# A change to a kernel

A Trainium2 kernel in Tile for eight cores. Each change is traced through the code before it is run; then its result is given, and at the end why.

## The inputs

From the reference program:

~~~python
kernel_name = 'mk_decoder_preln_d1_seqx_r2_f0b5b6'
~~~

The reference program's inputs, by name, type and shape, before any split over the cores:

~~~text
x: bfloat16 [2, 2048, 512]
ctx_1024: bfloat16 [2, 77, 512]
L0_attn_W_q: bfloat16 [512, 512]
L0_attn_W_k: bfloat16 [512, 512]
L0_attn_W_v: bfloat16 [512, 512]
L0_attn_W_o: bfloat16 [512, 512]
L0_ffn_weights: bfloat16 [512, 512]
L0_ffn_scale: bfloat16 [512]
L0_ffn_bias: bfloat16 [512]
~~~

## The kernel

This version passes the check below.

~~~python
import ml_dtypes
import numpy as np
import concourse.bass as bass
from concourse import mybir
B, S, D, H, DK, FC = 2, 2048, 512, 16, 32, 77
EPS = 1e-5
GELU_A = 0.044715
GELU_C = 1.5957691216057308
RC = 4.25
NPT = 18
NQ = 256
XCH = ((0, 0, 512), (1, 0, 512), (2, 0, 512), (3, 0, 256), (3, 256, 256))
OWNER = {0: (0, 0), 1: (0, 256), 2: (1, 0), 3: (1, 256), 4: (2, 0), 5: (2, 256), 6: (3, 0), 7: (4, 0)}
LAST = len(XCH) - 1
BLOCKS = [(0, (0, 1)), (1, (0, 1)), (0, (2,)), (1, (2,)), (0, (3,)), (1, (3,)), (2, (0, 1, 2, 3)), (3, (0, 1, 2, 3))]
BLOCKS += [(c, (4, 5)) for c in range(4)] + [(c, (6, 7)) for c in range(4)] + [(c, tuple(range(8))) for c in range(4, 8)]
def input_shard_spec():
    heads = (("core_b", "hbm"), None)
    return {
        "x": ("core_a", None, None),
        "ctx_1024": ("core_a", None, None),
        "L0_attn_W_q": heads,
        "L0_attn_W_k": heads,
        "L0_attn_W_v": heads,
    }
def _tables():
    inv = 1.0 / 10000.0 ** (np.arange(0, DK, 2, dtype=np.float32) / DK)
    ang = np.arange(S, dtype=np.float32)[None, :] * inv[:, None].astype(np.float32)
    cos = np.repeat(np.cos(ang), 2, axis=0)
    sin = np.repeat(np.sin(ang), 2, axis=0)
    sin[0::2] *= -1.0
    t = np.stack([np.tile(cos, (4, 1)), np.tile(sin, (4, 1))], axis=1)
    t = t.reshape(128, 2, 4, 512).transpose(2, 0, 1, 3)
    return np.ascontiguousarray(t).astype(np.float16)
class Clock:
    LAT = 0.2
    def __init__(self):
        self.t = {"pe": 0.0, "act": 0.0, "dve": 0.0, "pool": 0.0}
        self.mode = None
    def op(self, eng, cost, ready=0.0):
        start = max(self.t[eng], ready + self.LAT)
        self.t[eng] = start + cost
        return self.t[eng]
    def pe(self, cols, mode, ready=0.0):
        start = max(self.t["pe"] + (0.11 if mode != self.mode else 0.0), ready + self.LAT)
        self.mode = mode
        self.t["pe"] = start + cols / 1950.0
        return self.t["pe"]
def kernel(tc, ins, outs):
    nc = tc.nc
    bf, f32, f16, i32 = mybir.dt.bfloat16, mybir.dt.float32, mybir.dt.float16, mybir.dt.int32
    AF, ALU, ET = mybir.ActivationFunctionType, mybir.AluOpType, mybir.EngineType
    x, ctx = ins["x"], ins["ctx_1024"]
    out = outs[0]
    group = [list(range(8))]
    ck = Clock()
    rope_d = nc.inline_tensor(_tables(), name="rope_tables")
    cst = np.zeros((128, 256), np.float32)
    cst[:, :128] = np.eye(128)
    cst[np.arange(128), 128 + (np.arange(128) ^ 1)] = 1.0
    cst_d = nc.inline_tensor(cst.astype(ml_dtypes.bfloat16), name="const_mats")
    pid_pe = nc.tensor.partition_id()
    pid_sp = nc.sync.partition_id()
    slot0 = nc.tensor.snap((pid_pe // 4) * 4)
    tok0 = nc.sync.snap((pid_sp % 4) * 128)
    tok0s = nc.sync.snap((pid_sp % 4) * 64)
    with (
        tc.manual_schedule(engines={ET.PE, ET.Activation, ET.DVE, ET.Pool, ET.SP}),
        tc.sbuf_pool(name="const", bufs=1) as cp,
        tc.sbuf_pool(name="xin", bufs=2) as xp,
        tc.sbuf_pool(name="work", bufs=2) as wp,
        tc.sbuf_pool(name="once", bufs=1) as w1,
        tc.sbuf_pool(name="big", bufs=4) as bp,
        tc.sbuf_pool(name="od", bufs=4) as odp,
        tc.sbuf_pool(name="pt", bufs=NPT // 2) as pp,
        tc.psum_pool(name="ops", bufs=1) as ops,
        tc.psum_pool(name="mps", bufs=2) as mps,
    ):
        sps_pool = tc.psum_pool(name="sps", bufs=1)
        sps = sps_pool.__enter__()
        V_, A_, G_, T_ = nc.vector, nc.scalar, nc.gpsimd, nc.tensor
        xg = [bp.tile([128, 4, 512], bf, name="xg") for grp in range(4)]
        rope = [cp.tile([128, 2, 512], f16, name=f"rope{grp}") for grp in range(4)]
        cmat = cp.tile([128, 256], bf, name="cmat")
        ident, pswap = cmat[:, 0:128], cmat[:, 128:256]
        wraw = {nm: cp.tile([128, 512], bf, name=f"w{nm}") for nm in ("q", "k", "v")}
        A_.preload_act_table_set("natural_log_exp_and_others")
        def load_w(nm):
            nc.sync.dma_start(out=wraw[nm][:], in_=ins[f"L0_attn_W_{nm}"][:, :])
        for n in range(4):
            nc.sync.dma_start(out=xg[0][:, n, :], in_=x[0, n * 128 : (n + 1) * 128, :])
            if n == 0:
                nc.sync.dma_start(out=cmat[:], in_=cst_d[:, :])
        load_w("q")
        load_w("k")
        nc.sync.dma_start(out=rope[0][:], in_=rope_d[0])
        load_w("v")
        for grp in range(1, 4):
            nc.sync.dma_start(
                out=xg[grp][:],
                in_=x[0, grp * 512 : (grp + 1) * 512, :].rearrange("(n p) d -> p n d", p=128),
            )
            nc.sync.dma_start(out=rope[grp][:], in_=rope_d[grp])
        wo_raw = cp.tile([128, 4, 512], bf, name="wo_raw")
        nc.sync.dma_start(out=wo_raw[:], in_=ins["L0_attn_W_o"][:, :].rearrange("(n p) d -> p n d", p=128))
        wf_raw = cp.tile([128, 4, 512], bf, name="wf_raw")
        nc.sync.dma_start(out=wf_raw[:], in_=ins["L0_ffn_weights"][:, :].rearrange("(n p) d -> p n d", p=128))
        ctx_sb = cp.tile([FC, 512], bf, name="ctx_sb")
        nc.sync.dma_start(out=ctx_sb[:], in_=ctx[0, :, :])
        fscale = cp.tile([128, 4], bf, name="fscale")
        with nc.allow_non_contiguous_dma("small per-row scale"):
            nc.sync.dma_start(out=fscale[:], in_=ins["L0_ffn_scale"][:].rearrange("(n p) -> p n", p=128))
        biasb = cp.tile([128, 512], bf, name="biasb")
        nc.sync.dma_start(out=biasb[:], in_=ins["L0_ffn_bias"][:].unsqueeze(0).to_broadcast([128, 512]))
        xown = []
        for j, (grp, qo, nq) in enumerate(XCH):
            n = nq // 4
            t = cp.tile([n, 512], bf, name=f"xown{j}")
            off = tok0 if n == 128 else tok0s
            nc.sync.dma_start(out=t[:], in_=x[0, bass.ds(off + grp * 512 + qo, n), :])
            xown.append(t)
        dummy = cp.tile([128, 512], bf, name="dummy")
        V_.memset(dummy[:], 0.5)
        epsc = cp.tile([128, 1], f32, name="epsc")
        V_.memset(epsc[:], EPS)
        ones = cp.tile([128, 32], bf, name="ones")
        V_.memset(ones[:], 1.0)
        neghalf = cp.tile([128, 4], f32, name="neghalf")
        G_.memset(neghalf[:], -0.5)
        wtile = ops.tile([128, 2, NQ], f32, name="O")
        def warm(n):
            for _ in range(n):
                T_.matmul(wtile[:].rearrange("p a b -> p (a b)"), dummy[:, 0:128], dummy[:], start=True, stop=True)
        warm(8)
        xT = [cp.tile([128, 4, 512], bf, name=f"xT{grp}") for grp in range(4)]
        KT = [cp.tile([128, 512], bf, name=f"K{g}") for g in range(4)]
        QT = [cp.tile([128, 512], bf, name=f"Q{g}") for g in range(4)]
        V = [cp.tile([128, 4, 128], bf, name=f"V{grp}") for grp in range(4)]
        mv = [cp.tile([128, 4, 2], f32, name=f"mv{grp}") for grp in range(4)]
        nb = [cp.tile([128, 4], f32, name=f"nb{grp}") for grp in range(4)]
        rs = [cp.tile([128, 4], f32, name=f"rs{grp}") for grp in range(4)]
        def stats(grp, lo, hi):
            st = wp.tile([128, 2, 6], f32, name="st")
            for n in range(lo, hi):
                V_.bn_stats(st[:, n - lo, :], xg[grp][:, n, :])
            for n in range(lo, hi):
                V_.bn_aggr(mv[grp][:, n, :], st[:, n - lo, :])
        wT = {}
        def score_tile(three):
            return sps.tile([128, 3, 512], f32, name="s3") if three else sps.tile([128, 2, 512], f32, name="s2")
        def wtrans(nm):
            ps = score_tile(nm == "q")
            v = ps[:, 0:2, :].rearrange("p a b -> p (a b)").rearrange("p (d n) -> p d n", n=256)
            for dt in range(4):
                T_.matmul(v[:, dt, :], wraw[nm][:, dt * 128 : (dt + 1) * 128], cmat[:], start=True, stop=True)
            wT[nm] = cp.tile([128, 4, 256], bf, name=f"wT{nm}")
            return v, wT[nm]
        def ln_exp(grp, lo, hi):
            lv = wp.tile([128, 4], f32, name="lv")
            A_.activation(lv[:, lo:hi], mv[grp][:, lo:hi, 1], AF.Ln, bias=epsc[:, 0:1])
            A_.activation(rs[grp][:, lo:hi], lv[:, lo:hi], AF.Exp, scale=-0.5)
        xh = {}
        st23 = cp.tile([128, 2, 6], f32, name="st23")
        def normalise_x(eng, grp, n):
            t = wp.tile([128, 512], bf, name=f"xh{n % 2}")
            if eng is V_:
                V_.tensor_scalar(t[:], xg[grp][:, n, :], mv[grp][:, n, 0:1], rs[grp][:, n : n + 1], ALU.subtract, ALU.mult)
            else:
                G_.tensor_scalar(t[:], xg[grp][:, n, :], rs[grp][:, n : n + 1], nb[grp][:, n : n + 1], ALU.mult, ALU.add)
            xh[grp, n] = t
        def neg_mean_rstd(grp, lo, hi):
            G_.tensor_tensor(out=nb[grp][:, lo:hi], in0=mv[grp][:, lo:hi, 0], in1=rs[grp][:, lo:hi], op=ALU.mult)
            G_.tensor_scalar(nb[grp][:, lo:hi], nb[grp][:, lo:hi], -1.0, 0.0, ALU.mult, ALU.add)
        def group_rstd(grp, lo, hi):
            ve = wp.tile([128, 4], f32, name="ve")
            G_.tensor_scalar(ve[:, lo:hi], mv[grp][:, lo:hi, 1], 1.0, EPS, ALU.mult, ALU.add)
            G_.tensor_tensor(out=rs[grp][:, lo:hi], in0=ve[:, lo:hi], in1=neghalf[:, lo:hi], op=ALU.pow)
            neg_mean_rstd(grp, lo, hi)
        def rope_add(grp, t, dst, sl):
            r = wp.tile([128, 2, 256], bf, name="tt")
            V_.tensor_tensor(out=r[:], in0=t, in1=rope[grp][:, :, sl], op=ALU.mult)
            V_.tensor_tensor(out=dst[:, sl], in0=r[:, 0, :], in1=r[:, 1, :], op=ALU.add)
        def project(nm, t, grp, sl):
            for half in range(2):
                for dt in range(4):
                    T_.matmul(t[:, half, :], wT[nm][:, dt, half * 128 : half * 128 + 128], xT[grp][:, dt, sl], start=dt == 0, stop=dt == 3)
        def bank(t, i):
            return t[:, i, :].rearrange("p (a b) -> p a b", a=2)
        ha, hb = slice(0, 256), slice(256, 512)
        stats(0, 0, 2)
        ln_exp(0, 0, 2)
        psq, tq = wtrans("q")
        V_.bn_stats(st23[:, 0, :], xg[0][:, 2, :])
        normalise_x(V_, 0, 0)
        normalise_x(V_, 0, 1)
        A_.activation(tq[:], psq, AF.Copy)
        x01 = mps.tile([128, 2, 4, 128], bf, name="m")
        for n in range(2):
            for dt in range(4):
                T_.transpose(x01[:, n, dt, :], xh[0, n][:, dt * 128 : (dt + 1) * 128], ident)
        psk, tk = wtrans("k")
        A_.activation(tk[:], psk, AF.Copy)
        warm(3)
        V_.bn_stats(st23[:, 1, :], xg[0][:, 3, :])
        for n in range(2):
            V_.bn_aggr(mv[0][:, 2 + n, :], st23[:, n, :])
        group_rstd(0, 2, 4)
        for n in range(2):
            V_.tensor_copy(xT[0][:, :, n * 128 : (n + 1) * 128], x01[:, n, :, :])
        t2 = score_tile(True)
        t3 = score_tile(False)
        project("q", bank(t2, 0), 0, ha)
        normalise_x(V_, 0, 2)
        normalise_x(V_, 0, 3)
        rope_add(0, bank(t2, 0), QT[0], ha)
        project("k", bank(t3, 0), 0, ha)
        x23 = mps.tile([128, 2, 4, 128], bf, name="m")
        for n in range(2):
            for dt in range(4):
                T_.transpose(x23[:, n, dt, :], xh[0, 2 + n][:, dt * 128 : (dt + 1) * 128], ident)
        A_.activation(xT[0][:, :, 256:512].rearrange("p d (n t) -> p n d t", n=2), x23[:], AF.Copy)
        rope_add(0, bank(t3, 0), KT[0], ha)
        stats(1, 0, 2)
        group_rstd(1, 0, 2)
        ck.t.update(pe=0.0, act=0.0, dve=1.5, pool=1.5)
        k_ready = [0.0] + [1e9] * 7
        q_ready = [0.0] + [1e9] * 7
        v_ready = [1e9] * 8
        s_ready = [0.0, 0.0, 2.5] + [1e9] * 5
        psum = {"free": 0.0, "last": 0.0}
        def released(e):
            psum["free"], psum["last"] = psum["last"], e
            return e
        def evac(cost, e):
            return released(ck.op("dve", cost, e))
        def rotary_q(grp):
            p1 = mps.tile([128, 512], f32, name="m")
            for dt in range(4):
                if dt == 2:
                    yield 0.0, 1024, "hold"
                T_.matmul(p1[:], wT["q"][:, dt, 0:128], xT[grp][:, dt, :], start=dt == 0, stop=dt == 3)
                e = ck.pe(512, "f")
            ps = wp.tile([128, 512], bf, name="p1s")
            V_.tensor_copy(ps[:], p1[:])
            e = evac(0.65, e)
            t1 = wp.tile([128, 512], bf, name="t1")
            V_.tensor_tensor(out=t1[:], in0=ps[:], in1=rope[grp][:, 0, :], op=ALU.mult)
            ck.op("dve", 0.4)
            yield e, 512
            p2 = mps.tile([128, 512], f32, name="m")
            T_.matmul(p2[:], pswap, ps[:], start=True, stop=True)
            e = ck.pe(512, "f", e)
            t2 = wp.tile([128, 512], bf, name="t2")
            V_.tensor_tensor(out=t2[:], in0=p2[:], in1=rope[grp][:, 1, :], op=ALU.mult)
            e = evac(0.65, e)
            V_.tensor_tensor(out=QT[grp][:], in0=t1[:], in1=t2[:], op=ALU.add)
            e = ck.op("dve", 0.45)
            q_ready[2 * grp] = q_ready[2 * grp + 1] = e
        def v_half(hg):
            grp, o = hg // 2, 2 * (hg % 2)
            yield 0.0, 512
            ps = mps.tile([128, 2, 128], f32, name="m")
            for n in range(2):
                if n:
                    yield 0.0, 512, "hold"
                for dt in range(4):
                    T_.matmul(ps[:, n, :], xT[grp][:, dt, (o + n) * 128 : (o + n + 1) * 128], wT["v"][:, dt, :], start=dt == 0, stop=dt == 3)
                e = ck.pe(512, "f")
            V_.tensor_copy(V[grp][:, o : o + 2, :], ps[:])
            v_ready[hg] = evac(0.4, e)
        def rstd_of(hg):
            grp, o = hg // 2, 2 * (hg % 2)
            stats(grp, o, o + 2)
            group_rstd(grp, o, o + 2)
            s_ready[hg] = ck.op("pool", 1.3, ck.op("dve", 1.4))
        def normalised(hg, eng):
            grp, o = hg // 2, 2 * (hg % 2)
            for n in range(o, o + 2):
                normalise_x(eng, grp, n)
                e = ck.op("dve", 0.35, s_ready[hg]) if eng is V_ else ck.op("pool", 0.75, s_ready[hg])
            return e
        def turned(hg, e):
            grp, o = hg // 2, 2 * (hg % 2)
            yield e, 512
            ps = mps.tile([128, 4, 256], bf, name="m")
            for n in range(2):
                if n:
                    yield e, 512, "hold"
                for dt in range(4):
                    T_.transpose(ps[:, dt, n * 128 : (n + 1) * 128], xh[grp, o + n][:, dt * 128 : (dt + 1) * 128], ident)
                e2 = ck.pe(512, "f", e)
            V_.tensor_copy(xT[grp][:, :, o * 128 : o * 128 + 256], ps[:])
            x_ready[hg] = evac(0.65, e2)
        def rotated(nm, hg, pool):
            grp, o = hg // 2, 2 * (hg % 2)
            sl = slice(o * 128, o * 128 + 256)
            dst = KT[grp] if nm == "k" else QT[grp]
            if pool is mps:
                yield x_ready[hg], 1024
            else:
                yield x_ready[hg], 1024, "hold"
            pk = pool.tile([128, 2, 256], f32, name="m" if pool is mps else "O")
            for half in range(2):
                if half:
                    yield 0.0, 1024, "hold"
                for dt in range(4):
                    T_.matmul(pk[:, half, :], wT[nm][:, dt, half * 128 : half * 128 + 128], xT[grp][:, dt, sl], start=dt == 0, stop=dt == 3)
                e = ck.pe(1024, "f", x_ready[hg])
            rope_add(grp, pk[:], dst, sl)
            e = ck.op("dve", 0.65, e)
            if pool is mps:
                released(e)
            (k_ready if nm == "k" else q_ready)[hg] = ck.op("dve", 0.3)
        def keys(hg):
            yield from rotated("k", hg, mps)
        x_ready = [0.0] * 8
        def first_task():
            yield 0.3, 1024
            pk = mps.tile([128, 2, 256], f32, name="m")
            project("k", pk, 0, hb)
            e = ck.pe(2048, "f")
            rope_add(0, pk[:], KT[0], hb)
            evac(0.65, e)
            k_ready[1] = ck.op("dve", 0.3, e)
            e2 = normalised(2, G_)
            yield 0.3, 1024, "hold"
            pq = ops.tile([128, 2, NQ], f32, name="O")
            project("q", pq, 0, hb)
            e = ck.pe(2048, "f")
            rope_add(0, pq[:], QT[0], hb)
            q_ready[1] = ck.op("dve", 0.95, e)
            rstd_of(3)
            yield from turned(2, e2)
            n3 = normalised(3, G_)
            yield from rotated("k", 2, ops)
            yield from turned(3, n3)
            yield from rotated("k", 3, ops)
            rstd_of(4)
            yield from rotated("q", 2, mps)
            n4 = normalised(4, G_)
            yield from rotated("q", 3, ops)
            yield 0.0, 512
            ps = mps.tile([128, 4, 128], bf, name="m")
            for dt in range(4):
                T_.transpose(ps[:, dt, :], wraw["v"][:, dt * 128 : (dt + 1) * 128], ident)
            wT["v"] = cp.tile([128, 4, 128], bf, name="wTv")
            V_.tensor_copy(wT["v"][:], ps[:])
            e = evac(0.4, ck.pe(512, "f"))
            rstd_of(5)
            yield e, 0
            yield from v_half(0)
            yield from v_half(1)
            yield from turned(4, n4)
            n5 = normalised(5, G_)
            yield from v_half(2)
            yield from keys(4)
            rstd_of(6)
            yield from v_half(3)
            yield from turned(5, n5)
            n6 = normalised(6, G_)
            yield from v_half(4)
            yield from keys(5)
            rstd_of(7)
            yield from turned(6, n6)
            n7 = normalised(7, G_)
            yield from v_half(5)
            yield from keys(6)
            yield from turned(7, n7)
            yield from v_half(6)
            yield from keys(7)
            yield from v_half(7)
        def q_task(grp):
            yield 0.0, 1024
            yield from rotary_q(grp)
        late = {}
        def evac_t(dst, src, cols):
            V_.tensor_copy(dst, src)
            return evac(0.065 + cols * 0.52 / 1000, ck.t["pe"])
        def wo_task():
            woT = bp.tile([128, 4, 512], bf, name="xg")
            for g in range(4):
                yield 0.0, 512
                ps = mps.tile([128, 4, 128], bf, name="m")
                for m in range(4):
                    T_.transpose(ps[:, m, :], wo_raw[:, m, g * 128 : (g + 1) * 128], ident)
                ck.pe(512, "f")
                evac_t(woT[:, g, :], ps[:].rearrange("p a b -> p (a b)"), 512)
            late["woT"] = woT
        def wf_task():
            sg = bp.tile([128, 4, 512], bf, name="xg")
            sm = cp.tile([128, 4], f32, name="sgm")
            sst = cp.tile([128, 4, 6], f32, name="sst")
            smv = cp.tile([128, 4, 2], f32, name="smv")
            fs = cp.tile([128, 4], f32, name="fs32")
            V_.tensor_copy(fs[:], fscale[:])
            for n in range(4):
                G_.tensor_scalar(sg[:, n, :], wf_raw[:, n, :], 0.0, 2.0, ALU.is_ge, ALU.mult)
                e = ck.op("pool", 2.1)
                yield e, 0
            for n in range(4):
                V_.bn_stats(sst[:, n, :], sg[:, n, :])
                ck.op("dve", 0.65)
                yield ck.t["dve"], 0
            for n in range(4):
                V_.bn_aggr(smv[:, n, :], sst[:, n, :])
            V_.tensor_copy(sm[:], smv[:, :, 0])
            for n in range(4):
                V_.tensor_scalar(sg[:, n, :], sg[:, n, :], sm[:, n : n + 1], fs[:, n : n + 1], ALU.subtract, ALU.mult)
                e = ck.op("dve", 0.33)
                if n % 2:
                    yield ck.t["dve"], 0
            wfT = bp.tile([128, 4, 512], bf, name="xg")
            for dt in range(4):
                yield e, 512
                ps = mps.tile([128, 4, 128], bf, name="m")
                for n in range(4):
                    T_.transpose(ps[:, n, :], sg[:, n, dt * 128 : (dt + 1) * 128], ident)
                ck.pe(512, "f")
                evac_t(wfT[:, dt, :], ps[:].rearrange("p a b -> p (a b)"), 512)
            late["wfT"] = wfT
        def ctx_task():
            cm = cp.tile([FC, 1], f32, name="cm")
            cc = w1.tile([FC, 512], bf, name="cc")
            V_.tensor_reduce(out=cm[:], in_=ctx_sb[:], axis=mybir.AxisListType.X, op=ALU.add)
            V_.tensor_scalar(cm[:], cm[:], 1.0 / 512.0, None, ALU.mult)
            V_.tensor_scalar(cc[:], ctx_sb[:], cm[:, 0:1], None, ALU.subtract)
            yield ck.op("dve", 1.2), 512
            cT = cp.tile([128, 4, FC], bf, name="cT")
            ps = mps.tile([128, 4, 128], bf, name="m")
            for dt in range(4):
                T_.transpose(ps[:, dt, 0:FC], cc[:, dt * 128 : (dt + 1) * 128], ident[0:FC, 0:FC])
            ck.pe(512, "f")
            evac_t(cT[:], ps[:, :, 0:FC], 4 * FC)
            late["cT"] = cT
        fin = {}
        def tmp(shape, dt, final, name):
            return (fin["pool"] if final else mps).tile(shape, dt, name=name if final else "m")
        def row_rstd(src, n):
            st = wp.tile([128, 6], f32, name="lst")
            V_.bn_stats(st[:n], src)
            m = wp.tile([128, 2], f32, name="lmv")
            V_.bn_aggr(m[:n], st[:n])
            e = ck.op("dve", 0.75)
            r = wp.tile([128, 1], f32, name="lrs")
            ve = wp.tile([128, 1], f32, name="lve")
            G_.tensor_scalar(ve[:n], m[:n, 1:2], 1.0, EPS, ALU.mult, ALU.add)
            G_.tensor_tensor(out=r[:n], in0=ve[:n], in1=neghalf[:n, 0:1], op=ALU.pow)
            return r, ck.op("pool", 0.9, e)
        def transposed(src, n, final):
            ps = tmp([128, 4, 128], bf, final, "fxt")
            for dt in range(4):
                T_.transpose(ps[:, dt, :n], src[:n, dt * 128 : (dt + 1) * 128], ident[:n, :n])
            e = ck.pe(512, "f")
            xt = wp.tile([128, 4, 128], bf, name="lxt")
            if final:
                A_.activation(xt[:, :, :n], ps[:, :, :n], AF.Copy)
            else:
                V_.tensor_copy(xt[:, :, :n], ps[:, :, :n])
                e = evac(0.4, e)
            return xt, e
        def tail(j, rcv, ready, final):
            grp, qo, nq = XCH[j]
            n = nq // 4
            if not final:
                yield ready, 1024
            wo = tmp([128, 512], f32, final, "fwo")
            if final:
                T_.matmul(wo[:n], ident[:n, :n], xown[j][:], start=True, stop=False)
                warm_tail(2)
            for g in range(4):
                if g == 2 and not final:
                    yield 0.0, 1024, "hold"
                T_.matmul(wo[:n], rcv[:, bass.ds(slot0 + g, 1), :], late["woT"][:, g, :], start=g == 0 and not final, stop=g == 3)
                e = ck.pe(512, "f", ready)
            x1 = wp.tile([128, 512], bf, name="x1")
            if final:
                A_.activation(x1[:n], wo[:n], AF.Copy)
                r, er = row_rstd(wo[:n], n)
                warm_tail(2)
            else:
                V_.tensor_tensor(out=x1[:n], in0=wo[:n], in1=xown[j][:], op=ALU.add)
                e = evac(0.65, e)
                r, er = row_rstd(x1[:n], n)
            yield e, 512
            xt, e = transposed(x1, n, final)
            if final:
                warm_tail(1)
            yield e, 400
            hp = tmp([128, FC], f32, final, "fsm")
            for dt in range(4):
                T_.matmul(hp[:n], xt[:, dt, :n], late["cT"][:, dt, :], start=dt == 0, stop=dt == 3)
            e = ck.pe(400, "f", e)
            g = wp.tile([128, FC], bf, name="g")
            if final or fin.get("gelu"):
                A_.activation(g[:n], hp[:n], AF.Gelu_apprx_tanh, scale=r[:n, 0:1])
                e = max(e, er) + 0.5
                released(e)
            else:
                h = wp.tile([128, FC], f32, name="h")
                V_.tensor_scalar(h[:n], hp[:n], r[:n, 0:1], None, ALU.mult)
                evac(0.15, max(e, er))
                u = wp.tile([128, FC], f32, name="u")
                V_.tensor_tensor(out=u[:n], in0=h[:n], in1=h[:n], op=ALU.mult)
                V_.scalar_tensor_tensor(out=u[:n], in0=u[:n], scalar=1.0 / GELU_A, in1=h[:n], op0=ALU.add, op1=ALU.mult)
                e = ck.op("dve", 0.5)
                while ck.t["act"] < e and not state.get("drain"):
                    yield max(e - 2.5, ck.t["pe"] + 0.15), 0
                A_.activation(u[:n], u[:n], AF.Exp, scale=-GELU_C * GELU_A)
                e = ck.op("act", 0.15, e)
                V_.tensor_scalar(u[:n], u[:n], 1.0, None, ALU.add)
                V_.reciprocal(u[:n], u[:n])
                V_.tensor_tensor(out=g[:n], in0=u[:n], in1=h[:n], op=ALU.mult)
                e = ck.op("dve", 1.0, e)
            if final:
                op = tmp([128, 512], f32, final, "fop")
                T_.matmul(op[:n], ident[:n, :n], x1[:n], start=True, stop=False)
                warm_tail(3)
            yield e, 128
            gp = tmp([128, 128], bf, final, "fsm")
            T_.transpose(gp[:FC, :n], g[:n], ident[:n, :n])
            gT = wp.tile([128, 128], bf, name="gT")
            V_.tensor_copy(gT[:FC, :n], gp[:FC, :n])
            e = evac(0.15, ck.pe(128, "f", e))
            yield e, 512
            if not final:
                op = tmp([128, 512], f32, final, "fop")
            T_.matmul(op[:n], gT[:FC, :n], ctx_sb[:], start=not final, stop=True)
            e = ck.pe(512, "f", e)
            x2 = wp.tile([128, 512], bf, name="x2")
            if final:
                A_.activation(x2[:n], op[:n], AF.Copy)
                r, er = row_rstd(op[:n], n)
                warm_tail(2)
            else:
                V_.tensor_tensor(out=x2[:n], in0=op[:n], in1=x1[:n], op=ALU.add)
                e = evac(0.65, e)
                r, er = row_rstd(x2[:n], n)
            yield e, 512
            xt, e = transposed(x2, n, final)
            if final:
                warm_tail(1)
            yield e, 1024
            yp = tmp([128, 512], f32, final, "fwo")
            for dt in range(4):
                if dt == 2:
                    yield 0.0, 1024, "hold"
                T_.matmul(yp[:n], xt[:, dt, :n], late["wfT"][:, dt, :], start=dt == 0, stop=dt == 3)
                e = ck.pe(512, "f", e)
            y = wp.tile([128, 512], bf, name="y")
            V_.scalar_tensor_tensor(out=y[:n], in0=yp[:n], scalar=r[:n, 0:1], in1=biasb[:n], op0=ALU.mult, op1=ALU.add)
            evac(0.65, max(e, er))
            V_.tensor_scalar(y[:n], y[:n], 100.0, -100.0, ALU.min, ALU.max)
            yo = xp.tile([n, 512], bf, name=f"yo{n}")
            V_.tensor_tensor(out=yo[:], in0=x2[:n], in1=y[:n], op=ALU.add)
            ck.op("dve", 0.6)
            ev = (xp if n == 64 else w1).tile([n, 8, 512], bf, name=f"ev{n}")
            with tc.collective(replica_groups=group, shared_outs=[ev[:]], sems=1) as cc:
                cc.remote_dma_broadcast_einops(ev[:], yo[:], remote_sem=cc.sems[0], repeat="R p f -> S p R f")
                cc.wait_inc(cc.sems[0], 16, acquire=[ev[:]])
            t0 = grp * 512 + qo
            for b in range(2):
                nc.sync.dma_start(out=out[b, t0 : t0 + nq, :].rearrange("(r p) f -> p r f", p=n), in_=ev[:, 4 * b : 4 * b + 4, :])
        def warm_tail(k):
            if "warm" not in fin:
                fin["warm"] = fin["pool"].tile([128, 512], f32, name="fwarm")
            for _ in range(k):
                T_.matmul(fin["warm"][:], dummy[:, 0:128], dummy[:], start=True, stop=True)
        def pool_reciprocal(o, e):
            z = odp.tile([128, NQ], f32, name="rz")
            t = w1.tile([128, NQ], f32, name="rt")
            V_.tensor_scalar(z[:].bitcast(i32), o.bitcast(i32), 0x7FFFFFFF, None, ALU.bitwise_xor)
            e = ck.op("dve", 0.33, e)
            mul = lambda a, b, c: G_.tensor_tensor(out=a, in0=b, in1=c, op=ALU.mult)
            mul(t[:], o, z[:])
            G_.tensor_scalar(t[:], t[:], 1.0, -2.0 * RC, ALU.mult, ALU.add)
            mul(z[:], z[:], t[:])
            mul(t[:], o, z[:])
            G_.tensor_scalar(t[:], t[:], 1.0, 2.0 * RC * RC, ALU.mult, ALU.add)
            mul(z[:], z[:], t[:])
            return z, ck.op("pool", 3.5, e)
        snd = {}
        def normalise(c, o, e):
            X, off = OWNER[c]
            n = XCH[X][2] // 4
            if X not in snd:
                snd[X] = xp.tile([128, 8, n], bf, name=f"snd{n}")
            dst = [snd[X][:, lo + off // n : lo + (off + NQ) // n, :].rearrange("p a b -> p (a b)") for lo in (0, 4)]
            if c < 5:
                w, e = pool_reciprocal(o[:, 1, :], e)
                G_.tensor_tensor(out=w[:], in0=o[:, 0, :], in1=w[:], op=ALU.mult)
                for d in dst:
                    G_.tensor_scalar(d, w[:], -1.0 / RC**4, 0.0, ALU.mult, ALU.add)
                e = ck.op("pool", 1.5, e)
            else:
                r = w1.tile([128, NQ], f32, name="rcp")
                if X < LAST:
                    V_.reciprocal(r[:], o[:, 1, :])
                    e = ck.op("dve", 1.7, e)
                else:
                    lr = w1.tile([128, NQ], f32, name="lr")
                    A_.activation(lr[:], o[:, 1, :], AF.Ln)
                    A_.activation(r[:], lr[:], AF.Exp, scale=-1.0)
                    A_.preload_act_table_set("gelu_apprx_tanh_and_others")
                    fin["gelu"] = True
                V_.tensor_tensor(out=dst[0], in0=o[:, 0, :], in1=r[:], op=ALU.mult)
                V_.tensor_copy(dst[1], dst[0])
                e = ck.op("dve", 0.55, e)
            return e
        def exchange(X, e):
            n = XCH[X][2] // 4
            rcv = xp.tile([128, 8, n], bf, name=f"rcv{n}")
            with tc.collective(replica_groups=group, shared_outs=[rcv[:]], sems=1) as cc:
                cc.remote_dma_broadcast_einops(rcv[:], snd[X][:], remote_sem=cc.sems[0], rearrange="R p S f -> S p R f")
                cc.wait_inc(cc.sems[0], 16, acquire=[rcv[:]])
            tasks.append(tail(X, rcv, e + 2.5, X == LAST))
        tasks = [first_task(), q_task(2), wo_task(), ctx_task(), wf_task(), q_task(3)]
        Ptile, exp_end = {}, {}
        avq = []
        state = {"O": None, "o_free": 0.0, "width": 1}
        od, begun = {}, set()
        left = {X: sum(len(k) for c, k in BLOCKS if OWNER[c][0] == X) for X in range(len(XCH))}
        parts = {c: sum(1 for d, _ in BLOCKS if d == c) for c, _ in BLOCKS}
        active = []
        def heads():
            while len(active) < state["width"] and tasks:
                advance([tasks.pop(0), None], new=True)
            held = [a for a in active if len(a[1]) > 2]
            return held or active
        def advance(a, new=False):
            try:
                a[1] = next(a[0])
                if new:
                    active.append(a)
            except StopIteration:
                if not new:
                    active.remove(a)
        def ready_at(a):
            w = a[1]
            return w[0] if len(w) > 2 or w[1] == 0 else max(w[0], psum["free"])
        def av_ready(c, kp, first, last):
            e = max(exp_end[c, kp], v_ready[kp])
            return max(e, state["o_free"]) if first else e
        def emit_av():
            c, kp, first, last = avq.pop(0)
            e = av_ready(c, kp, first, last)
            X, off = OWNER[c]
            if first:
                state["O"] = ops.tile([128, 2, NQ], f32, name="O")
            O = state["O"]
            kg = kp // 2
            for which in range(2):
                for f in range(2):
                    kn = 2 * (kp % 2) + f
                    for h in range(4):
                        lhsT = V[kg][:, kn, 32 * h : 32 * h + 32] if which == 0 else ones[:]
                        T_.matmul(
                            O[32 * h : 32 * h + 32, which, :], lhsT, Ptile[c, kp, h][:, f, :],
                            start=first and f == 0 and which == 0, stop=last and f == 1, tile_position=(0, 32 * h), skip_group_check=True,
                        )
                    e2 = ck.pe(NQ, "c", e)
            if not last:
                left[X] -= 1
                return
            left[X] -= 1
            if X == LAST:
                exchange(X, normalise(c, O, e2))
                return
            if c not in od:
                od[c] = odp.tile([128, 2, NQ], f32, name="od")
            if c in begun:
                V_.tensor_tensor(out=od[c][:], in0=O[:], in1=od[c][:], op=ALU.add)
            else:
                V_.tensor_copy(od[c][:], O[:])
            begun.add(c)
            state["o_free"] = e2 = ck.op("dve", 0.65, e2)
            parts[c] -= 1
            if parts[c] == 0:
                e2 = normalise(c, od[c], e2)
            if left[X] == 0:
                exchange(X, e2)
        def fill(limit):
            kind = None
            while True:
                now = ck.t["pe"]
                if now >= limit:
                    return
                hs = heads()
                slack = SLACK
                fit = [a for a in hs if ready_at(a) + ck.LAT <= now + 0.05 and now + a[1][1] / 1950.0 + 0.1 <= limit + slack]
                av_ok = avq and av_ready(*avq[0]) + ck.LAT <= now + 0.05 and now + 0.64 <= limit + slack
                if kind == "av" and len(avq) <= AVMAX + 2:
                    fit = [a for a in fit if a[1][1] == 0 or len(a[1]) > 2]
                if kind == "f" and len(avq) <= AVMAX + 2:
                    av_ok = False
                if av_ok and len(avq) > AVMAX:
                    emit_av()
                    kind = "av"
                elif fit:
                    kind = "f" if fit[0][1][1] else kind
                    advance(fit[0])
                elif av_ok:
                    kind = "av"
                    emit_av()
                else:
                    nxt = [ready_at(a) for a in hs] + ([av_ready(*avq[0])] if avq else [])
                    nxt = [v for v in nxt if now < v + ck.LAT < limit]
                    if not nxt:
                        return
                    ck.t["pe"] = min(nxt) + ck.LAT
        SLACK, AVMAX = 0.6, 5
        hist = []
        units = []
        for c, kps in BLOCKS:
            for kp in kps:
                for h in range(4):
                    units.append((c, kp, h, kp == kps[0], kp == kps[-1]))
        u1, nbatch = 0, 0
        while u1 < len(units):
            u0, size = u1, 2 if nbatch % 2 else 3
            u1, nbatch = u0 + size, nbatch + 1
            state["width"] = 2 if u0 >= 100 else 1
            batch = units[u0:u1]
            while True:
                need = max(max(k_ready[kp], q_ready[c]) for c, kp, _, _, _ in batch)
                now = ck.t["pe"]
                if need <= now + 0.3:
                    break
                hs = heads()
                if hs and ready_at(hs[0]) <= now + 0.05 and (need > 1e8 or now + hs[0][1][1] / 1950.0 <= need + 0.3):
                    advance(hs[0])
                elif avq and av_ready(*avq[0]) <= now and now + 0.65 <= need:
                    emit_av()
                else:
                    ck.t["pe"] = min([need] + [ready_at(a) for a in hs[:1] if ready_at(a) > now + 0.05])
            nb_ = len(batch)
            s = score_tile(size == 3)
            sv = s[:].rearrange("p b (f n) -> p b f n", f=2)
            for f in range(2):
                for i, (c, kp, h, _, _) in enumerate(batch):
                    kn, qo = 2 * (kp % 2) + f, NQ * (c % 2)
                    T_.matmul(
                        sv[:, i, f, :], KT[kp // 2][32 * h : 32 * h + 32, kn * 128 : (kn + 1) * 128], QT[c // 2][32 * h : 32 * h + 32, qo : qo + NQ],
                        start=True, stop=True, tile_position=(32 * h, 0),
                    )
            e = ck.pe(2 * NQ, "r", hist[-2] if len(hist) > 1 else 0.0)
            pt = pp.tile([128, size, 2, NQ], bf, name=f"pt_{size}")
            A_.activation(pt[:, :nb_], sv[:, :nb_], AF.Exp, scale=DK ** -0.5)
            e = ck.op("act", 0.051 + 0.4267 * nb_, e)
            hist.append(e)
            for i, (c, kp, h, first, last) in enumerate(batch):
                Ptile[c, kp, h] = pt[:, i]
                if h == 3:
                    exp_end[c, kp] = e
                    avq.append((c, kp, first, last))
            while len(avq) > (NPT * 5) // 8 - 3:
                if v_ready[avq[0][1]] > 1e8:
                    advance(heads()[0])
                else:
                    emit_av()
            if u1 >= len(units):
                break
            fill(hist[-2] + ck.LAT if len(hist) > 1 else ck.t["pe"])
        state["drain"] = True
        sps_pool.__exit__(None, None, None)
        fin_pool = tc.psum_pool(name="fps", bufs=1)
        fin["pool"] = fin_pool.__enter__()
        while avq:
            fit = [a for a in heads() if len(a[1]) > 2 or ready_at(a) <= ck.t["pe"]]
            if fit and av_ready(*avq[0]) > ck.t["pe"]:
                advance(fit[0])
            else:
                emit_av()
        while heads():
            advance(min(heads(), key=ready_at))
        fin_pool.__exit__(None, None, None)
~~~

## The check

Each version is built for the chip and then run in the instruction-level simulator with its race detector on. The run must end, and the outputs must be finite and agree with the reference within bounds. A version can fail by a data race, a semaphore race, a deadlock, NaN or inf, wrong values, a read of memory that it has not written, or a refusal by the build. The simulator fills memory that was never written with NaN and refuses most reads of bytes that still belong to an earlier tile. Tile gives a tile its slot at its first write; tiles of one tag take their slots in the order in which the code first writes them, while other ready work may be reordered; a deadlock over slots is found when the kernel is built.

## Change 1, to the kernel above

~~~diff
--- before.py
+++ after.py
@@ -435,14 +435,14 @@
         fin = {}
         def tmp(shape, dt, final, name):
             return (fin["pool"] if final else mps).tile(shape, dt, name=name if final else "m")
-        def row_rstd(src, n):
-            st = wp.tile([128, 6], f32, name="lst")
+        def row_rstd(src, n, final):
+            st = (w1 if final else wp).tile([128, 6], f32, name="lst" + "f" * final)
             V_.bn_stats(st[:n], src)
-            m = wp.tile([128, 2], f32, name="lmv")
+            m = (w1 if final else wp).tile([128, 2], f32, name="lmv" + "f" * final)
             V_.bn_aggr(m[:n], st[:n])
             e = ck.op("dve", 0.75)
-            r = wp.tile([128, 1], f32, name="lrs")
-            ve = wp.tile([128, 1], f32, name="lve")
+            r = (w1 if final else wp).tile([128, 1], f32, name="lrs" + "f" * final)
+            ve = (w1 if final else wp).tile([128, 1], f32, name="lve" + "f" * final)
             G_.tensor_scalar(ve[:n], m[:n, 1:2], 1.0, EPS, ALU.mult, ALU.add)
             G_.tensor_tensor(out=r[:n], in0=ve[:n], in1=neghalf[:n, 0:1], op=ALU.pow)
             return r, ck.op("pool", 0.9, e)
@@ -451,7 +451,7 @@
             for dt in range(4):
                 T_.transpose(ps[:, dt, :n], src[:n, dt * 128 : (dt + 1) * 128], ident[:n, :n])
             e = ck.pe(512, "f")
-            xt = wp.tile([128, 4, 128], bf, name="lxt")
+            xt = (w1 if final else wp).tile([128, 4, 128], bf, name="lxt" + "f" * final)
             if final:
                 A_.activation(xt[:, :, :n], ps[:, :, :n], AF.Copy)
             else:
@@ -466,31 +466,27 @@
             wo = tmp([128, 512], f32, final, "fwo")
             if final:
                 T_.matmul(wo[:n], ident[:n, :n], xown[j][:], start=True, stop=False)
-                warm_tail(2)
             for g in range(4):
                 if g == 2 and not final:
                     yield 0.0, 1024, "hold"
                 T_.matmul(wo[:n], rcv[:, bass.ds(slot0 + g, 1), :], late["woT"][:, g, :], start=g == 0 and not final, stop=g == 3)
                 e = ck.pe(512, "f", ready)
-            x1 = wp.tile([128, 512], bf, name="x1")
+            x1 = (w1 if final else wp).tile([128, 512], bf, name="x1" + "f" * final)
             if final:
                 A_.activation(x1[:n], wo[:n], AF.Copy)
-                r, er = row_rstd(wo[:n], n)
-                warm_tail(2)
+                r, er = row_rstd(wo[:n], n, final)
             else:
                 V_.tensor_tensor(out=x1[:n], in0=wo[:n], in1=xown[j][:], op=ALU.add)
                 e = evac(0.65, e)
-                r, er = row_rstd(x1[:n], n)
+                r, er = row_rstd(x1[:n], n, final)
             yield e, 512
             xt, e = transposed(x1, n, final)
-            if final:
-                warm_tail(1)
             yield e, 400
             hp = tmp([128, FC], f32, final, "fsm")
             for dt in range(4):
                 T_.matmul(hp[:n], xt[:, dt, :n], late["cT"][:, dt, :], start=dt == 0, stop=dt == 3)
             e = ck.pe(400, "f", e)
-            g = wp.tile([128, FC], bf, name="g")
+            g = (w1 if final else wp).tile([128, FC], bf, name="g" + "f" * final)
             if final or fin.get("gelu"):
                 A_.activation(g[:n], hp[:n], AF.Gelu_apprx_tanh, scale=r[:n, 0:1])
                 e = max(e, er) + 0.5
@@ -514,11 +510,10 @@
             if final:
                 op = tmp([128, 512], f32, final, "fop")
                 T_.matmul(op[:n], ident[:n, :n], x1[:n], start=True, stop=False)
-                warm_tail(3)
             yield e, 128
             gp = tmp([128, 128], bf, final, "fsm")
             T_.transpose(gp[:FC, :n], g[:n], ident[:n, :n])
-            gT = wp.tile([128, 128], bf, name="gT")
+            gT = (w1 if final else wp).tile([128, 128], bf, name="gT" + "f" * final)
             V_.tensor_copy(gT[:FC, :n], gp[:FC, :n])
             e = evac(0.15, ck.pe(128, "f", e))
             yield e, 512
@@ -526,19 +521,16 @@
                 op = tmp([128, 512], f32, final, "fop")
             T_.matmul(op[:n], gT[:FC, :n], ctx_sb[:], start=not final, stop=True)
             e = ck.pe(512, "f", e)
-            x2 = wp.tile([128, 512], bf, name="x2")
+            x2 = (w1 if final else wp).tile([128, 512], bf, name="x2" + "f" * final)
             if final:
                 A_.activation(x2[:n], op[:n], AF.Copy)
-                r, er = row_rstd(op[:n], n)
-                warm_tail(2)
+                r, er = row_rstd(op[:n], n, final)
             else:
                 V_.tensor_tensor(out=x2[:n], in0=op[:n], in1=x1[:n], op=ALU.add)
                 e = evac(0.65, e)
-                r, er = row_rstd(x2[:n], n)
+                r, er = row_rstd(x2[:n], n, final)
             yield e, 512
             xt, e = transposed(x2, n, final)
-            if final:
-                warm_tail(1)
             yield e, 1024
             yp = tmp([128, 512], f32, final, "fwo")
             for dt in range(4):
@@ -546,7 +538,7 @@
                     yield 0.0, 1024, "hold"
                 T_.matmul(yp[:n], xt[:, dt, :n], late["wfT"][:, dt, :], start=dt == 0, stop=dt == 3)
                 e = ck.pe(512, "f", e)
-            y = wp.tile([128, 512], bf, name="y")
+            y = (w1 if final else wp).tile([128, 512], bf, name="y" + "f" * final)
             V_.scalar_tensor_tensor(out=y[:n], in0=yp[:n], scalar=r[:n, 0:1], in1=biasb[:n], op0=ALU.mult, op1=ALU.add)
             evac(0.65, max(e, er))
             V_.tensor_scalar(y[:n], y[:n], 100.0, -100.0, ALU.min, ALU.max)
@@ -760,16 +752,19 @@
             if u1 >= len(units):
                 break
             fill(hist[-2] + ck.LAT if len(hist) > 1 else ck.t["pe"])
-        state["drain"] = True
+        state["drain"], state["width"] = True, 3
         sps_pool.__exit__(None, None, None)
         fin_pool = tc.psum_pool(name="fps", bufs=1)
         fin["pool"] = fin_pool.__enter__()
-        while avq:
-            fit = [a for a in heads() if len(a[1]) > 2 or ready_at(a) <= ck.t["pe"]]
-            if fit and av_ready(*avq[0]) > ck.t["pe"]:
-                advance(fit[0])
-            else:
+        while avq or heads():
+            now = ck.t["pe"]
+            hs = heads()
+            nxt = min(hs, key=ready_at) if hs else None
+            if avq and (not hs or av_ready(*avq[0]) <= max(now, ready_at(nxt))) and not (hs and len(nxt[1]) > 2):
                 emit_av()
-        while heads():
-            advance(min(heads(), key=ready_at))
+            elif len(nxt[1]) > 2 or ready_at(nxt) <= now + 0.6:
+                advance(nxt)
+            else:
+                warm_tail(1)
+                ck.t["pe"] += 0.27
         fin_pool.__exit__(None, None, None)
~~~

### Trace

1. The diff, hunk by hunk.
 - `row_rstd` gains `final`. Its tiles `lst`, `lmv`, `lrs`, `lve` become `lstf`, `lmvf`, `lrsf`, `lvef` in `w1` (bufs=1) for the final tail.
 - `transposed`: `lxt` becomes `lxtf` in `w1` when final.
 - `tail`: `x1`, `g`, `gT`, `x2`, `y` get `w1` twins, and every `warm_tail` in it is removed.
 - Drain: `state["width"]` becomes 3. One loop now mixes `emit_av`, `advance` and `warm_tail(1)`, the last writing PSUM tag `fwarm`.

2. Names and arguments. `final` is `X == LAST`, a bool, so `"f" * final` is `""` or `"f"`. All four calls of `row_rstd` pass three arguments. `w1` is opened in the `with`. Closed.

3. SBUF space, in bytes per partition, tiles rounded up to 32.
 - `cp`: rope 8192, cmat 512, wraw 3072, wo_raw and wf_raw 8192, ctx_sb 1024, biasb 1024, xown 5120, dummy 1024, xT 16384, K/Q/V 12288, wT 5120, cT 640, small tiles 832. Sum 63424.
 - `xp`: snd 2048+1024, rcv 2048+1024, yo 1024+1024, ev64 8192, which is 16384, twice 32768.
 - `wp`: ten 1024-byte tags plus 1312, twice 23104.
 - `w1` before: cc, rt, rcp, lr at 1024 each and ev128 at 8192, which is 12288.
 - `bp` 16384; `odp` 4×3072 = 12288; `pp` 9×5120 = 46080.
 - Total before: 206336. New tags: 4×32 + 4×1024 + 160 + 256 = 4640 with rounding. Total 210976.
 The Trainium skill's SBUF page gives 224 KiB less 16 KiB of descriptor scratch, about 212992. About 2016 bytes remain. It closes, narrowly; a different rounding or a further reservation is the residual risk.

4. PSUM. Before the drain: `s3` 3 banks, `s2` 2, `O` 1, `m` 2, which is 8. After `sps_pool.__exit__`, `fps` holds `fwo`, `fxt`, `fsm`, `fop`, `fwarm`, one bank each: 5+1+2 = 8. No tag is added. Closed.

5. Can `warm_tail` run before its pool exists? Its only remaining call is in the drain loop, after `fin["pool"] = fin_pool.__enter__()`. The first call creates `fwarm`; its slot waits for the old score tiles' last Exp reads. Those Exps depend on matmuls earlier in PE order, so no cycle forms. It reads `dummy`, which was memset in full. Nothing else uses the `fwarm` bank. Closed.

6. The bufs=1 twins, for a self-wait. The final tail writes `lstf`, `lmvf`, `lvef`, `lrsf` and `lxtf` twice.
 - First `lxtf`: its readers are the four `hp` matmuls, issued before the second `transposed`.
 - First `lrsf`: its reader is the Gelu `scale=r[:n, 0:1]`, issued before the second `row_rstd`.
 - First `lstf`, `lmvf` and `lvef` are consumed inside their own call.
 - `x1f`, `gf`, `gTf`, `x2f` and `yf` are written as one tile each.
 Only one tail is final, so each second tile waits on earlier instructions only. Closed.

7. Does width 3 put three tails on a two-slot `wp` tag? `x1` lives from the wo evacuation until the `x2` add, over several yields. Three non-final tails interleaved there would make the third `x1` write on DVE wait for the first tail's later DVE add: a deadlock. Which tails live at the drain must be counted.
 - BLOCKS give 64 AV steps. X=0 ends at step 28, X=1 at 32, X=2 at 48, X=3 at 56, X=4 at 64.
 - Exp costs about 0.44 us a unit, about 1.75 us per AV step. From step 32 to the last unit is about 56 us of ACT.
 - Width is already 2 from unit 100. A tail costs about 3.2 us of PE and roughly 10 us of chained latency. PE per 1.75 us carries about 0.45 of scores and 0.52 of AV, so each step leaves about 0.78 us before mode changes.
 - Ahead of the tails stand q_task(2), wo, ctx, wf and q_task(3), about 5 us of PE. Steps 32 to 64 offer about 25 us, against 5 for those and 6.4 for tails 0 and 1.
 Tails 0 and 1 should therefore have ended before width becomes 3. What remains is tail 2, tail 3 and the final tail. Two use `wp` with two slots, and the third uses the `w1` twins. This rests on an estimate of the clock rather than an exact run of it, but the margin is wide.

8. Other tags with tails 2, 3, 4 together. `rcv64`, `snd64`, `yo64`, `ev64` have two slots in `xp` and exactly two users (X=3, X=4). `ev128` in `w1` is needed by tail 2 alone at that point. `h` and `u` serve at most two non-final tails. Closed.

9. `mps` under the new loop. Each `m` tile is written and evacuated between ordinary yields; where a yield falls inside (`g == 2`, `dt == 2`) it is a "hold". With a held task `heads()` returns `held`, and the guard `not (hs and len(nxt[1]) > 2)` bars `emit_av`, so `advance(nxt)` follows. `heads()` may still start a task during a hold: a non-final tail only reaches its first yield, and the final tail writes `fwo`, not `m`. Closed.

10. The final tail starts without a first yield, so its `rcv` matmuls may enter the PE queue ahead of steps of tails 2 and 3. Is there a cycle across cores? `exchange(LAST)` was already issued, and its `snd` rests on earlier AV and normalise work. All cores run one order. PE stalls until the data arrives, then continues; the later collectives of tails 2 and 3 are not needed for it. A delay only.

11. Open accumulation groups. `fop` gets `start=True` with `x1`, then yields, and later the `gT` matmul with `start=False`. Other tails and warm matmuls can fall between. By the skill's PSUM page, `first_mm` clears bits only in its own bank, and `fop` has its own bank, as has `fwarm`. The sum survives. Removing warm matmuls removes no wait, since nothing reads their tile.

12. Loop termination. With `avq` and no heads, `emit_av` runs. With `avq` empty, `nxt` exists, so it advances or adds 0.27 to `ck.t["pe"]`. All `ready` values are finite by then, so the warm branch ends. `exchange` in `emit_av` appends the tail before the next `heads()`, so the last task is not lost. Closed.

13. Activation tables. After `preload_act_table_set("gelu_apprx_tanh_and_others")` a tail past its `fin.get("gelu")` test could still issue Exp. The skill's ScalarE page says a compiler pass loads the set each activation needs. That costs time, not values.

14. Weighing. The riskiest new access is the third live tail, with its `x1` and `lxt`; the line that closes it is `(w1 if final else wp).tile([128, 512], bf, name="x1" + "f" * final)`. Residual risks are a third non-final tail at the drain (deadlock) and the 2 KiB of SBUF margin (refusal). Neither follows from the printed lines, so a pass is forecast.

Verdict before the run: it passes the check (chance of passing: 77 in 100).

### Result

The version passed the check.

## Why change 1 passed

A near version deadlocked:

~~~text
concourse.bass_interp.DeadlockException: Deadlock detected!
Tile x1_2988 (needed by I-2989, InstActivation from kernel.py::476) is waiting for a slot of tag 'x1' (without tag= or offset=, a tile's tag is its name) of pool 'work' (bufs=2); all of that tag's slots are held by x1_2627, x1_2943.
If the tiles on a line above must be live at the same time, raise bufs= for their tag or give some of them another tag.
Core 0, ins I-2991, InstBNStats from kernel.py::440 deadlocked waiting for instruction I-2989, InstActivation from kernel.py::476 to complete in instruction I-2991
[cut]
~~~

From that version to this one (the hunks that bear on the fault; 4 others are left out):

~~~diff
--- before.py
+++ after.py
@@ -436,12 +436,12 @@
         def tmp(shape, dt, final, name):
             return (fin["pool"] if final else mps).tile(shape, dt, name=name if final else "m")
-        def row_rstd(src, n):
-            st = wp.tile([128, 6], f32, name="lst")
+        def row_rstd(src, n, final):
+            st = (w1 if final else wp).tile([128, 6], f32, name="lst" + "f" * final)
             V_.bn_stats(st[:n], src)
-            m = wp.tile([128, 2], f32, name="lmv")
+            m = (w1 if final else wp).tile([128, 2], f32, name="lmv" + "f" * final)
             V_.bn_aggr(m[:n], st[:n])
             e = ck.op("dve", 0.75)
-            r = wp.tile([128, 1], f32, name="lrs")
-            ve = wp.tile([128, 1], f32, name="lve")
+            r = (w1 if final else wp).tile([128, 1], f32, name="lrs" + "f" * final)
+            ve = (w1 if final else wp).tile([128, 1], f32, name="lve" + "f" * final)
             G_.tensor_scalar(ve[:n], m[:n, 1:2], 1.0, EPS, ALU.mult, ALU.add)
             G_.tensor_tensor(out=r[:n], in0=ve[:n], in1=neghalf[:n, 0:1], op=ALU.pow)
@@ -472,12 +472,12 @@
                 T_.matmul(wo[:n], rcv[:, bass.ds(slot0 + g, 1), :], late["woT"][:, g, :], start=g == 0 and not final, stop=g == 3)
                 e = ck.pe(512, "f", ready)
-            x1 = wp.tile([128, 512], bf, name="x1")
+            x1 = (w1 if final else wp).tile([128, 512], bf, name="x1" + "f" * final)
             if final:
                 A_.activation(x1[:n], wo[:n], AF.Copy)
-                r, er = row_rstd(wo[:n], n)
+                r, er = row_rstd(wo[:n], n, final)
             else:
                 V_.tensor_tensor(out=x1[:n], in0=wo[:n], in1=xown[j][:], op=ALU.add)
                 e = evac(0.65, e)
-                r, er = row_rstd(x1[:n], n)
+                r, er = row_rstd(x1[:n], n, final)
             yield e, 512
             xt, e = transposed(x1, n, final)
@@ -522,12 +522,12 @@
             T_.matmul(op[:n], gT[:FC, :n], ctx_sb[:], start=not final, stop=True)
             e = ck.pe(512, "f", e)
-            x2 = wp.tile([128, 512], bf, name="x2")
+            x2 = (w1 if final else wp).tile([128, 512], bf, name="x2" + "f" * final)
             if final:
                 A_.activation(x2[:n], op[:n], AF.Copy)
-                r, er = row_rstd(op[:n], n)
+                r, er = row_rstd(op[:n], n, final)
             else:
                 V_.tensor_tensor(out=x2[:n], in0=op[:n], in1=x1[:n], op=ALU.add)
                 e = evac(0.65, e)
-                r, er = row_rstd(x2[:n], n)
+                r, er = row_rstd(x2[:n], n, final)
             yield e, 512
             xt, e = transposed(x2, n, final)
~~~

The risk is three tails alive in the drain with two slots per `wp` tag. `state["drain"], state["width"] = True, 3` admits the final tail beside two others, and `x1` stays live until the add `in0=op[:n], in1=x1[:n]`, several yields later.

The near version shows it. Its x1_2988, written by the final tail's `A_.activation(x1[:n], wo[:n], AF.Copy)`, waits while x1_2627 and x1_2943 hold both slots. The message does not name those tails; X=2 and X=3 are likely. The DVE's I-2991, the `bn_stats`, waits for that activation I-2989. Both read `wo`, so Tile's same-bank ordering of two engines is the likely link. The adds that would free a held `x1` are also DVE work, likely queued behind I-2991, which closes the cycle.

The rule is the message's: tiles of one tag share that tag's slots, and here each tag of the bufs=2 pool has two. Here `x1 = (w1 if final else wp).tile([128, 512], bf, name="x1" + "f" * final)` gives the only final tail its own tag. `x2` and `lrs`, which also live across yields, get the same twin. A bufs=1 twin suffices: the first `lrsf` is read by the Gelu before the second `row_rstd` writes again. The added 4640 bytes bring SBUF to 210976 of about 208 KiB.

On a chip. No chip run of this version is shown, and a pass in the simulator leaves that open.

The trace in hindsight. The forecast was right. Step 7 decided it: it asked whether three live tails could hold a two-slot tag and named the twin that prevents it; step 6 showed that the twins do not wait on themselves. Step 7's claim that tails 0 and 1 had ended rests on a rough clock estimate; the near message does not contradict it, but it does not name the tails, and a two-slot tag can show no more than two holders. The pass settles the two open doubts of step 14: no third non-final tail blocks this schedule, and the build accepts the SBUF total with about 2016 bytes left by the trace's sum, which recounts the same.

To carry over. When a change lets one more software-pipelined task run at once, count the tiles of each tag that stay live across yields against `bufs=`, and give the extra task its own tags if the count exceeds it. Check that each single-slot twin is fully read before its next write.
